# A change to a kernel

A Trainium2 kernel in raw Bass. Each change is traced through the code before it is run; then its result is given, and at the end why.

## The inputs

The reference program's inputs, by name, type and shape:

~~~text
L0_attn_x: float32 [16, 512, 256]
L0_attn_Wq: float32 [512, 256]
L0_attn_Wkv_down: float32 [64, 256]
L0_attn_Wk_up: float32 [512, 64]
L0_attn_Wv_up: float32 [512, 64]
L0_attn_Wo: float32 [256, 512]
L0_ffn_w_gate: float32 [704, 256]
L0_ffn_w_up: float32 [704, 256]
L0_ffn_w_down: float32 [256, 704]
~~~

## The kernel

This version passes the check below. Parts that the changes do not touch are left out, as marked.

~~~python
from contextlib import ExitStack
import concourse.bass as bass
from concourse import mybir
ALU = mybir.AluOpType
ACT = mybir.ActivationFunctionType
AX = mybir.AxisListType
F32 = mybir.dt.float32
F32R = mybir.dt.float32r
U32 = mybir.dt.uint32
P = 128
BLOCK = 16
EXPONENT = 0x7F800000
MAGIC = 1.5 * 2.0 ** 22
LEAST_SCALE = 1e-12
SHRINK = 1.0 + 2.0 ** -22
LN_EPS = 1e-5
SCALE_STEPS = 4
ROUND_STEPS = 3
class At:
    def __init__(self, c, k=0, i=None):
        self.c, self.k, self.i = c, k, i
    def plus(self, d):
        return At(self.c + d, self.k, self.i)
    def over(self, n):
        return At(self.c // n, self.k // n, self.i)
    def times(self, n, d=0):
        return At(self.c * n + d, self.k * n, self.i)
    def value(self):
        return self.c if self.i is None else self.i * self.k + self.c
    def n(self, per=1, add=0):
        return self.times(per, add).value()
    def any(self, per=1, add=0):
        return self.i is not None or self.c * per + add > 0
    def within(self, n):
        return self.i is not None or 0 <= self.c < n
def transformer_layer(nc, x, Wq, Wkv_down, Wk_up, Wv_up, Wo, w_gate, w_up, w_down, out):
    B, T, D = x.shape
    R = Wkv_down.shape[0]
    HD = Wq.shape[0]
    DH = 64
    H = HD // DH
    I = w_gate.shape[0]
    PAIRS = H // 2
    QH = 4
    CH = T // P
    KD = D // P
    HALF = I // 2
    IB = [(a, min(P, HALF - a)) for a in range(0, HALF, P)]
    NB = len(IB)
    SLOTS = B * H
    assert R == DH == 64 and H == 2 * CH and T == 512 and KD == 2 and HALF % BLOCK == 0 and NB == 3
    assert B % 2 == 0 and B >= 6
    with ExitStack() as ctx:
        def sb(name, shape, dt=F32):
            return ctx.enter_context(nc.sbuf_tensor(name, shape, dt))
        def sem(name):
            return ctx.enter_context(nc.semaphore(name))
        x_in = sb("x_in", [P, 2, CH, D])
        acc = sb("acc", [P, 2, CH, D])
        xn = sb("xn", [P, 2, D])
        xq = sb("xq", [P, 2, D])
        xt_hi = sb("xt_hi", [P, 2, 2 * KD, T], F32R)
        xt_lo = sb("xt_lo", [P, 2, 2 * KD, T], F32R)
        lat = sb("lat", [P, 2, T], F32R)
        lat1 = sb("lat1", [R + 1, 2, T], F32R)
        lat_tok = sb("lat_tok", [P, 2, CH, P], F32R)
        lat_tok_lo = sb("lat_tok_lo", [P, 2, CH, R], F32R)
        q_hi = sb("q_hi", [P, QH, T], F32R)
        q_lo = sb("q_lo", [R + 1, QH, T], F32R)
        with nc.sbuf_tensor("weights_in", [P, (2 * CH + 2) * T], F32) as stage:
            pflat = stage[:, :]
        probs = sb("probs", [P, 2, T])
        probs_hi = sb("probs_hi", [P, CH, T], F32R)
        probs_lo = sb("probs_lo", [P, CH, T], F32R)
        raw = sb("raw", [P, 2, T])
        inv_b = sb("inv_b", [R, 2, T])
        on = sb("on", [P, T])
        on_hi = sb("on_hi", [P, PAIRS, T], F32R)
        on_lo = sb("on_lo", [P, PAIRS, T], F32R)
        hid = sb("hid", [P, 2, HALF])
        hq = sb("hq", [P, 2, NB * P])
        ht_hi = sb("ht_hi", [P, 2, NB, P], F32R)
        ht_lo = sb("ht_lo", [P, 2, NB, P], F32R)
        h_norm = sb("h_norm", [P, HALF])
        x_norm = sb("x_norm", [P, D])
        NBH, NBX = HALF // BLOCK, D // BLOCK
        h_small = sb("h_small", [P, 2, 4, NBH])
        x_small = sb("x_small", [P, 2, 4, NBX])
        wgu_hi = sb("wgu_hi", [P, KD, 2 * I], F32R)
        wgu_lo = sb("wgu_lo", [P, KD, 2 * I], F32R)
# ... lines 91 to 101 left out
        den = sb("den", [32, 2, T // 32])
        inv_den = sb("inv_den", [32, 2, T // 32])
        stats = sb("stats", [P, 2, 6])
        mean_var = sb("mean_var", [P, 2, 2])
        rstd = sb("rstd", [P, 2, 2])
        minus_half = sb("minus_half", [P, 1])
        inv_rows = nc.dram_tensor("inv_rows", (2, T), F32).ap()
        aflat = acc[:, :, :, :].rearrange("p a b c -> p (a b c)")
        NR = -(-I // P)
# ... lines 111 to 123 left out
        def psum(name):
            return ctx.enter_context(nc.psum_tensor(name, [P, 512], F32))
        mx = [psum("mx0"), psum("mx1")]
        st = [psum("st0"), psum("st1")]
        po = psum("po")
        m0, m1, m2 = psum("m0"), psum("m1"), psum("m2")
        x_loaded = [[sem(f"x_loaded{b}{c}") for c in range(CH)] for b in range(2)]
# ... lines 131 to 144 left out
        x_norm_done = sem("x_norm_done")
        x_round = sem("x_round")
        x_grid = sem("x_grid")
        xq_done = sem("xq_done")
        stats_step = sem("stats_step")
        rstd_step = sem("rstd_step")
        xn_done = sem("xn_done")
        xt_psum = sem("xt_psum")
# ... lines 153 to 170 left out
        exp_done = sem("exp_done")
        p_lo_pool = sem("p_lo_pool")
        p_lo_dve = sem("p_lo_dve")
        pv_done = sem("pv_done")
        raw_done = sem("raw_done")
        den_moved = sem("den_moved")
        inv_done = sem("inv_done")
        inv_stored = sem("inv_stored")
        inv_spread = sem("inv_spread")
        on_done = sem("on_done")
# ... lines 181 to 189 left out
        h_round = sem("h_round")
        h_grid = sem("h_grid")
        hq_done = sem("hq_done")
        ht_psum = sem("ht_psum")
# ... lines 194 to 200 left out
        def next_chunk(t):
            s = t.over(H)
            n = s.plus(1).times(CH, t.c % H)
            return n if t.c % H < CH and n.within(B * CH) else None
        def norm_chunk(t):
            return next_chunk(t.plus(1))
        def q_pair(t):
            m = t.plus(3).over(2)
            return m if t.c % 2 and m.within(B * PAIRS) else None
        def lat_seq(t):
            s = t.over(H).plus(1)
            return s if t.c % H == 4 and s.within(B) else None
        def ltok_seq(t):
            s = t.over(H).plus(1)
            return s if t.c % H == 5 and s.within(B) else None
        def wov_half(t):
            s = t.over(H).plus(-1)
            m = s.times(2, t.c % H - 3)
            return m if t.c % H in (3, 4) and m.within(B * 2) else None
        def gu_slot(t):
            return t if t.within(SLOTS) else None
        def last_m0(t):
            return wov_half(t.plus(-1))
        LEAD = [At(c) for c in range(-H - 1, 0)]
        TAIL = [At(SLOTS + c) for c in range(5)]
        def lead_slots(slot):
            for t in LEAD:
                slot(t)
        def all_slots(eng, slot):
            for c in range(2 * H):
                slot(At(c))
            with eng.Fori(1, B // 2 - 1) as i:
                for c in range(2 * H):
                    slot(At(c, 2 * H, i))
            for c in range(SLOTS - 2 * H, SLOTS):
                slot(At(c))
            for t in TAIL:
                slot(t)
        def early_jobs():
            yield ("lat", None, P, KD * P, wl_hi[:, :, :].rearrange("p k c -> p (k c)"),
                   wl_lo[:, :, :].rearrange("p k c -> p (k c)"), 1.0)
            for k in range(KD):
                yield ("qk", k, P, H * R, wqk_hi[:, k, :], wqk_lo[:, k, :], DH ** -0.5)
            for m in range(0, PAIRS, 2):
                yield ("wo_t", m, P, 2 * D, wo_t[:, m:m + 2, :].rearrange("p a d -> p (a d)"), None, 1.0)
            for m in range(0, PAIRS, 2):
                yield ("ov", m, P, 2 * D, wov_hi[:, m:m + 2, :].rearrange("p a d -> p (a d)"),
                       wov_lo[:, m:m + 2, :].rearrange("p a d -> p (a d)"), 1.0)
        def late_jobs():
            for w, off in ((gate_w, 0), (up_w, I)):
                for n in range(0, NR, 4):
                    for k in range(KD):
                        rows = min(4 * P, I - n * P)
                        a = off + n * P
                        yield ("gu", (w, k, n, rows), P, rows, wgu_hi[:, k, a:a + rows], wgu_lo[:, k, a:a + rows], 1.0)
            for j in range(2):
                for n, (a, w) in enumerate(IB):
                    yield ("down", (j * HALF + a, w), w, D, wd_hi[0:w, j, n, :], wd_lo[0:w, j, n, :], 0.5)
        spare = aflat[:, (NR + 1) * D:(NR + 1) * D + 8 * NBH].rearrange("p (r k b) -> p r k b", r=2, k=4)
        w_small = [h_small[:, 0, :, :], h_small[:, 1, :, :], spare[:, 0, :, :], spare[:, 1, :, :]]
        def w_set(n):
            return h_norm if n % 2 == 0 else on
        EARLY = list(early_jobs())
        JOBS = EARLY + list(late_jobs())
        WBANKS = [st[0], st[1], po, m0]
        LOWS = [sum(job[5] is not None for job in JOBS[:n]) for n in range(len(JOBS) + 1)]
        def lead_work(t):
            i = t.c + H + 1
            quants = (min(2 * i, len(WQUANT)), min(2 * i + 2, len(WQUANT)))
            ends = [0, 0, 0, 0, 1, 1, 1, 1, 1]
            late = [0, 0, 0, 0, 4, 6, 8, 8, len(JOBS) - len(EARLY)]
            last = [ends[n] * len(EARLY) + late[n] * ends[n] for n in range(H + 1)]
            return range(*quants), range(last[i - 1] if i else 0, last[i])
        WQUANT = []
        for w in (gate_w, up_w):
            WQUANT += [(w[:, n, :], min(P, I - n * P), D) for n in range(NR)]
        for n in range(KD):
            WQUANT += [(down_w[:, n, j * HALF:(j + 1) * HALF], P, HALF) for j in range(2)]
        block = ctx.enter_context(nc.Block())
        @block.sync
        def _(sp):
            def load_x(s, c):
                if s.i is None and s.c == 1 and c == 0:
                    sp.wait_ge(w_psum, len(EARLY))
                if s.i is None and s.c >= 2:
                    sp.wait_ge(down_taken, s.plus(-2).n(H, 2 * c + 1))
                sp.dma_start(x_in[:, s.c % 2, c, :], x[s.value(), c * P:(c + 1) * P, :]).then_inc(x_loaded[s.c % 2][c], 16)
            load_x(At(0), 0)
            full = (I // P) * P
            for n, (dst, src) in enumerate(((gate_w, w_gate), (up_w, w_up))):
                sp.dma_start(dst[:, 0:I // P, :], src[0:full, :].rearrange("(n p) d -> p n d", p=P)).then_inc(f_loaded[n], 16)
                sp.dma_start(dst[0:I - full, I // P, :], src[full:I, :]).then_inc(f_loaded[n], 16)
            for c in range(1, CH):
                load_x(At(0), c)
            sp.dma_start(wq_w, Wq.rearrange("(n p) d -> p n d", p=P)).then_inc(w_loaded, 16)
            sp.dma_start(wo_w, Wo.rearrange("(n p) e -> p n e", p=P)).then_inc(w_loaded, 16)
            for u in range(2):
                sp.dma_start(latw[u * R:(u + 1) * R, :], Wkv_down).then_inc(w_loaded, 16)
            sp.wait_ge(zeroed, 1)
            for u in range(2):
                for dst, src in ((wk_bd, Wk_up), (wv_bd, Wv_up)):
                    sp.dma_start(dst[u * DH:(u + 1) * DH, :, u * R:(u + 1) * R],
                                 src.rearrange("(n u p) r -> u p n r", u=2, p=DH)[u]).then_inc(w_loaded, 16)
            sp.dma_start(down_w, w_down.rearrange("(n p) i -> p n i", p=P)).then_inc(f_loaded[2], 16)
            def slot(t):
                u = t.plus(1)
                if u.within(SLOTS):
                    sp.wait_ge(neg_done, u.n(1, 1))
                    sp.dma_start(q_lo[R:R + 1, u.c % QH, :].bitcast(F32), neg_max[:, u.c % 2, :].bitcast(F32)).then_inc(neg_placed[u.c % 2], 16)
                u = t.plus(-3)
                if u.within(SLOTS):
                    sp.wait_ge(inv_stored, u.n(16, 16))
                    sp.dma_start(inv_b[:, u.c % 2, :], inv_rows[u.c % 2:u.c % 2 + 1, :].broadcast_to([R, T])).then_inc(inv_spread, 16)
                u = t.plus(-2)
                if u.within(SLOTS):
                    sp.wait_ge(raw_done, u.n(1, 1))
                    sp.dma_start(den[:, u.c % 2, :], raw[R:R + 1, u.c % 2, :]).then_inc(den_moved, 16)
                    sp.wait_ge(inv_done, u.n(1, 1))
                    sp.dma_start(inv_rows[u.c % 2].rearrange("(p j) -> p j", p=32), inv_den[:, u.c % 2, :]).then_inc(inv_stored, 16)
                m = wov_half(t)
                if m is not None:
                    s, j = m.over(2), m.c % 2
                    if t.i is None:
                        sp.wait_ge(out_done, m.n(1, 1))
                    sp.dma_start(out[s.value(), j * 2 * P:(j + 1) * 2 * P, :].rearrange("(c p) d -> p c d", p=P),
                                 acc[:, s.c % 2, 2 * j:2 * j + 2, :]).then_inc(out_stored[s.c % 2][j], 16)
                s = t.plus(-2).over(H).plus(2)
                if t.c % 2 == 0 and s.plus(-1).within(B - 1):
                    load_x(s, (t.c - 2) % H // 2)
            lead_slots(slot)
            all_slots(sp, slot)
            for b in range(2):
                for j in range(2):
                    sp.wait_ge(out_stored[b][j], 16 * B // 2)
        @block.gpsimd
        def _(pool):
            pool.memset(pflat[:, NR * D + KD * I:NR * D + KD * I + 2 * PAIRS * P], 0.0).then_inc(zeroed, 1)
            pool.memset(ident[:, :], 0.0).then_inc(const_ready, 1)
# ... lines 339 to 342 left out
            def blocks(ap):
                return ap.rearrange("p (b e) -> p b e", e=BLOCK)
            def times_blocks(dst, src, per_block):
                rows, cols = src.shape
                return pool.tensor_tensor(blocks(dst), blocks(src),
                                          per_block.unsqueeze(2).broadcast_to([rows, cols // BLOCK, BLOCK]), ALU.mult)
            def weight_norm(q):
                w, rows, cols = WQUANT[q]
                if q >= 2:
                    pool.wait_ge(wq_done, q - 1)
                pool.wait_ge(w_scales, SCALE_STEPS * (q + 1))
                times_blocks(w_set(q)[0:rows, 0:cols], w[0:rows, :], w_small[q % 4][0:rows, 3, 0:cols // BLOCK]).then_inc(w_norm_done, 1)
            def weights(t, half):
                for q in lead_work(t)[0][half:half + 1]:
                    w, rows, cols = WQUANT[q]
                    if q == 0:
                        weight_norm(0)
                    if q + 1 < len(WQUANT):
                        weight_norm(q + 1)
                    ratio = w_set(q)[0:rows, 0:cols]
                    pool.wait_ge(w_round, ROUND_STEPS * (q + 1))
                    pool.tensor_tensor(ratio, ratio, hid[0:rows, q % 2, 0:cols], ALU.subtract).then_inc(w_grid, 1)
                    pool.wait_ge(w_grid, q + 1)
                    times_blocks(w[0:rows, :], ratio, w_small[q % 4][0:rows, 1, 0:cols // BLOCK]).then_inc(wq_done, 1)
            def probs_low(t, kc):
                if t.within(SLOTS):
                    pool.wait_ge(exp_done, t.n(CH, kc + 1))
                    if t.any(CH, kc + 1 - CH):
                        pool.wait_ge(pv_done, t.n(CH, kc + 1 - CH))
                    pool.tensor_tensor(probs_lo[:, kc, :], probs[:, kc % 2, :], probs_hi[:, kc, :].bitcast(F32),
                                       ALU.subtract).then_inc(p_lo_pool, 1)
            def slot(t):
                u = t.plus(-3)
                if u.within(SLOTS):
                    v, m = u.c % 2, u.over(2)
                    pool.wait_ge(inv_spread, u.n(16, 16))
                    if m.any():
                        pool.wait_ge(on_hi_done, m.n())
                    if m.any():
                        pool.wait_ge(on_lo_done, m.n())
                    if v and t.within(SLOTS):
                        pool.wait_ge(hq_done, t.n())
                        pool.wait_ge(p_lo_pool, t.n(CH - 1))
                    elif v:
                        pool.wait_ge(hq_done, SLOTS)
                        pool.wait_ge(p_lo_pool, SLOTS * (CH - 1))
                    if v and norm_chunk(t.plus(-1)) is not None:
                        pool.wait_ge(xq_done, norm_chunk(t.plus(-1)).n(1, 1))
                    pool.tensor_tensor(on[v * R:(v + 1) * R, :], raw[0:R, v, :], inv_b[:, v, :], ALU.mult).then_inc(on_done, 1)
                    if v:
                        pool.wait_ge(on_done, u.n(1, 1))
                n = norm_chunk(t)
                if n is not None:
                    pool.wait_ge(stats_step, n.n(4, 4))
                    pool.tensor_tensor(rstd[:, n.c % 2, 1:2], rstd[:, n.c % 2, 0:1], minus_half[:, :],
                                       ALU.pow).then_inc(rstd_step, 1)
                if t.i is None and t.c < 0:
                    weights(t, 0)
                probs_low(t, 0)
                if t.within(SLOTS):
                    if t.any():
                        pool.wait_ge(hq_done, t.n())
                    pool.wait_ge(h_scales, t.n(SCALE_STEPS, SCALE_STEPS))
                    times_blocks(h_norm[:, :], hid[:, t.c % 2, :], h_small[:, t.c % 2, 3, :]).then_inc(h_norm_done, 1)
                probs_low(t, 1)
                if n is not None:
                    if n.any():
                        pool.wait_ge(xq_done, n.n())
                    pool.wait_ge(x_scales, n.n(SCALE_STEPS, SCALE_STEPS))
                    times_blocks(x_norm[:, :], xn[:, n.c % 2, :], x_small[:, n.c % 2, 3, :]).then_inc(x_norm_done, 1)
                if t.i is None and t.c < 0:
                    weights(t, 1)
                if t.within(SLOTS):
                    pool.wait_ge(h_round, t.n(ROUND_STEPS, ROUND_STEPS))
                    if t.any(1, -1):
                        pool.wait_ge(ht_psum, t.n(1, -1))
                    pool.tensor_tensor(h_norm[:, :], h_norm[:, :], hid[:, t.c % 2, :], ALU.subtract).then_inc(h_grid, 1)
                    pool.wait_ge(h_grid, t.n(1, 1))
                    times_blocks(hq[:, t.c % 2, 0:HALF], h_norm[:, :], h_small[:, t.c % 2, 1, :]).then_inc(hq_done, 1)
                probs_low(t, 2)
                if u.within(SLOTS) and u.c % 2:
                    m = u.over(2)
                    pool.wait_ge(on_hi_done, m.n(1, 1))
                    if m.over(PAIRS).any(2):
                        pool.wait_ge(wov_psum, m.over(PAIRS).n(2))
                    pool.tensor_tensor(on_lo[:, m.c % PAIRS, :], on[:, :], on_hi[:, m.c % PAIRS, :].bitcast(F32),
                                       ALU.subtract).then_inc(on_lo_done, 1)
                if n is not None:
                    pool.wait_ge(x_round, n.n(ROUND_STEPS, ROUND_STEPS))
                    if n.any(1, -1):
                        pool.wait_ge(xt_psum, n.n(1, -1))
                    pool.tensor_tensor(x_norm[:, :], x_norm[:, :], xq[:, n.c % 2, :], ALU.subtract).then_inc(x_grid, 1)
                    pool.wait_ge(x_grid, n.n(1, 1))
                    times_blocks(xq[:, n.c % 2, :], x_norm[:, :], x_small[:, n.c % 2, 1, :]).then_inc(xq_done, 1)
            lead_slots(slot)
            all_slots(pool, slot)
        @block.scalar
        def _(act):
            def jobs(numbers):
                for n in numbers:
                    _, _, rows, cols, hi, _, factor = JOBS[n]
                    act.wait_ge(w_psum, n + 1)
                    act.activation(hi, WBANKS[n % 4][0:rows, 0:cols], ACT.Copy, scale=factor).then_inc(w_hi_done, 1)
            def slot(t):
                def exp(kc):
                    if t.within(SLOTS):
                        act.wait_ge(st_psum, t.n(CH, kc + 1))
                        if t.any(CH, kc + 1 - CH):
                            act.wait_ge(pv_done, t.n(CH, kc + 1 - CH))
                        act.activation(probs_hi[:, kc, :], st[kc % 2][:, :], ACT.Exp).then_inc(exp_hi_done, 1)
                        if kc == 1 and t.any():
                            act.wait_ge(p_lo_dve, t.n())
                        elif kc != 1 and t.any(CH - 1, kc // 2 + kc // 3):
                            act.wait_ge(p_lo_pool, t.n(CH - 1, kc // 2 + kc // 3))
                        act.activation(probs[:, kc % 2, :], st[kc % 2][:, :], ACT.Exp).then_inc(exp_done, 1)
                if t.within(SLOTS):
                    act.wait_ge(gate_psum, t.n(1, 1))
                    if t.any(1, -1):
                        act.wait_ge(h_grid, t.n(1, -1))
                    act.activation(hid[:, t.c % 2, :], m0[:, 0:HALF], ACT.Tanh, scale=0.5).then_inc(tanh_done, 1)
                u = t.plus(1)
                if u.within(SLOTS):
                    act.wait_ge(mt_psum, u.n(1, 1))
                    if u.over(2).any(16):
                        act.wait_ge(neg_placed[u.c % 2], u.over(2).n(16))
                    act.activation(neg_max[:, u.c % 2, :], m2[0:CH, 0:P], ACT.Copy, scale=-1.0).then_inc(neg_done, 1)
                u = t.plus(-2)
                if u.within(SLOTS):
                    act.wait_ge(ht_psum, u.n(1, 1))
                    act.activation(ht_hi[:, u.c % 2, :, :], m2[:, 0:NB * P].rearrange("p (k q) -> p k q", k=NB),
                                   ACT.Copy).then_inc(ht_hi_done, 1)
# ... lines 474 to 476 left out
                if u.within(SLOTS):
                    act.wait_ge(pv_done, u.n(CH, CH))
                    if u.any(1, -1):
                        act.wait_ge(on_done, u.n(1, -1))
                    act.activation(raw[:, u.c % 2, :], po[:, :], ACT.Copy).then_inc(raw_done, 1)
                exp(2)
                exp(3)
# ... lines 484 to 498 left out
                if n is not None:
                    c, b = n.c % CH, n.over(CH).c % 2
                    act.wait_ge(xt_psum, n.n(1, 1))
                    act.activation(xt_hi[:, b, :, c * P:(c + 1) * P], m2[:, :].rearrange("p (k q) -> p k q", k=2 * KD),
                                   ACT.Copy).then_inc(xt_hi_done, 1)
# ... lines 504 to 509 left out
                if u.within(SLOTS) and u.c % 2:
                    m = u.over(2)
                    act.wait_ge(on_done, u.n(1, 1))
                    if m.over(PAIRS).any(2):
                        act.wait_ge(wov_psum, m.over(PAIRS).n(2))
# ... lines 515 to 520 left out
        def _(dve):
            def scales(src, small, step, done):
                rows, cols = src.shape
                b = src.rearrange("p (b e) -> p b e", e=BLOCK)
                least = 2 * LEAST_SCALE if step is h_scales else LEAST_SCALE
                dve.tensor_reduce(small[:, 0, :], b, AX.X, ALU.max, apply_absolute_value=True).then_inc(step, 1)
                dve.wait_ge(step, done.n(SCALE_STEPS, 1))
                dve.tensor_scalar(small[:, 2, :], small[:, 0, :], SHRINK / 6.0, SHRINK * least, ALU.mult, ALU.max).then_inc(step, 1)
                dve.tensor_scalar(small[:, 1, :], small[:, 0, :], 1.0 / 6.0, least, ALU.mult, ALU.max).then_inc(step, 1)
                dve.wait_ge(step, done.n(SCALE_STEPS, 2))
                dve.reciprocal(small[:, 3, :], small[:, 2, :]).then_inc(step, 1)
            def to_grid(a, e, step, done):
                dve.tensor_scalar(e.bitcast(U32), a.bitcast(U32), EXPONENT, None, ALU.bitwise_and).then_inc(step, 1)
                dve.wait_ge(step, done.n(ROUND_STEPS, 1))
                dve.tensor_scalar(e, e, 1.0, MAGIC, ALU.max, ALU.mult).then_inc(step, 1)
                dve.wait_ge(step, done.n(ROUND_STEPS, 2))
                dve.tensor_tensor(a, a, e, ALU.add).then_inc(step, 1)
            def jobs(numbers):
                for n in numbers:
                    _, _, rows, cols, hi, lo, factor = JOBS[n]
                    if lo is not None:
                        dve.wait_ge(w_hi_done, n + 1)
                        dve.scalar_tensor_tensor(lo, WBANKS[n % 4][0:rows, 0:cols], factor, hi.bitcast(F32),
                                                 ALU.mult, ALU.subtract).then_inc(w_lo_done, 1)
            def max_rows(t, qc):
                u = t.plus(2)
                if u.within(SLOTS):
                    dve.wait_ge(mx_psum, u.n(CH, qc + 1))
                    dve.tensor_reduce(row_max[:, u.c % 2, qc:qc + 1], mx[qc % 2][:, :], AX.X, ALU.max).then_inc(mx_taken, 1)
            def weight_scales(q):
                w, rows, cols = WQUANT[q]
                if q in (0, NR, 2 * NR):
                    dve.wait_ge(f_loaded[q // NR], 16 * (2 if q < 2 * NR else 1))
                if q >= 4:
                    dve.wait_ge(wq_done, q - 3)
                scales(w[0:rows, :], w_small[q % 4][0:rows, :, 0:cols // BLOCK], w_scales, At(q))
            def weights(t, half):
                for q in lead_work(t)[0][half:half + 1]:
                    w, rows, cols = WQUANT[q]
                    for a in range(q + 2 if q else 0, min(q + 3, len(WQUANT))):
                        weight_scales(a)
                    dve.wait_ge(w_norm_done, q + 1)
                    if q >= 2:
                        dve.wait_ge(w_grid, q - 1)
                    to_grid(w_set(q)[0:rows, 0:cols], hid[0:rows, q % 2, 0:cols], w_round, At(q))
            def slot(t):
                n = norm_chunk(t)
                if n is not None:
                    s, c, b = n.over(CH), n.c % CH, n.c % 2
                    chunk = x_in[:, s.c % 2, c, :]
                    dve.wait_ge(x_loaded[s.c % 2][c], s.over(2).n(16, 16))
                    dve.bn_stats(stats[:, b, :], chunk).then_inc(stats_step, 1)
                    dve.wait_ge(stats_step, n.n(4, 1))
                    dve.memset(rstd[:, b, 0:1], LN_EPS).then_inc(stats_step, 1)
                    dve.bn_aggr(mean_var[:, b, :], stats[:, b, :]).then_inc(stats_step, 1)
                    dve.wait_ge(stats_step, n.n(4, 3))
                    dve.tensor_tensor(rstd[:, b, 0:1], mean_var[:, b, 1:2], rstd[:, b, 0:1], ALU.add).then_inc(stats_step, 1)
                if t.i is None and t.c < 0:
                    weights(t, 0)
                if t.within(SLOTS):
                    h = hid[:, t.c % 2, :]
                    dve.wait_ge(tanh_done, t.n(1, 1))
                    dve.scalar_tensor_tensor(h, h, 1.0, m0[:, 0:HALF], ALU.add, ALU.mult).then_inc(silu_done, 1)
                    dve.wait_ge(up_psum, t.n(1, 1))
                    dve.wait_ge(silu_done, t.n(1, 1))
                    dve.tensor_tensor(h, h, m1[:, 0:HALF], ALU.mult).then_inc(hid_done, 1)
                max_rows(t, 0)
                max_rows(t, 1)
                u = t.plus(-2)
                if u.within(SLOTS):
                    dve.wait_ge(ht_hi_done, u.n(1, 1))
                    dve.tensor_tensor(ht_lo[:, u.c % 2, :, :], m2[:, 0:NB * P].rearrange("p (k q) -> p k q", k=NB),
                                      ht_hi[:, u.c % 2, :, :].bitcast(F32), ALU.subtract).then_inc(ht_lo_done, 1)
                if t.within(SLOTS):
                    dve.wait_ge(hid_done, t.n(1, 1))
                    if t.any(1, -1):
                        dve.wait_ge(hq_done, t.n(1, -1))
                    scales(h, h_small[:, t.c % 2, :, :], h_scales, t)
                max_rows(t, 2)
                max_rows(t, 3)
                if u.within(SLOTS):
                    s, c, j = u.over(H), u.c % H // 2, u.c % 2
                    a = acc[:, s.c % 2, c, :]
                    dve.wait_ge(down_psum, u.n(1, 1))
                    if j:
                        dve.wait_ge(down_taken, u.n())
                        before = a
                    else:
                        if s.over(2).any(16):
                            dve.wait_ge(out_stored[s.c % 2][c // 2], s.over(2).n(16))
                        before = x_in[:, s.c % 2, c, :]
                    dve.tensor_tensor(a, m0[:, 0:D], before, ALU.add).then_inc(down_taken, 1)
                if n is not None:
                    dve.wait_ge(rstd_step, n.n(1, 1))
                    if n.any(1, -1):
                        dve.wait_ge(xt_psum, n.n(1, -1))
                    dve.tensor_scalar(xn[:, b, :], chunk, mean_var[:, b, 0:1], rstd[:, b, 1:2],
                                      ALU.subtract, ALU.mult).then_inc(xn_done, 1)
                    dve.wait_ge(xn_done, n.n(1, 1))
                    if n.any(1, -1):
                        dve.wait_ge(xq_done, n.n(1, -1))
                    scales(xn[:, b, :], x_small[:, b, :, :], x_scales, n)
                if t.within(SLOTS):
                    dve.wait_ge(h_norm_done, t.n(1, 1))
                    to_grid(h_norm[:, :], hid[:, t.c % 2, :], h_round, t)
                s = lat_seq(t)
                if s is not None:
                    dve.wait_ge(lat_hi_done, s.n(2, 1))
                    low = lat[R:P, s.c % 2, :]
                    dve.tensor_tensor(low, m1[R:P, :], low.bitcast(F32), ALU.subtract).then_inc(lat_lo_done, 1)
                m = q_pair(t)
                if m is not None:
                    for v in range(2):
                        h = 2 * m.c % QH + v
                        dve.wait_ge(q_hi_done, m.n(4, 2 * v + 2))
                        dve.tensor_tensor(q_lo[0:R, h, :], m1[v * R:(v + 1) * R, :], q_hi[v * R:(v + 1) * R, h, :].bitcast(F32),
                                          ALU.subtract).then_inc(q_lo_done, 1)
                if t.i is None and t.c < 0:
                    weights(t, 1)
                m = wov_half(t)
                if m is not None:
                    s, j = m.over(2), m.c % 2
                    a = acc[:, s.c % 2, 2 * j:2 * j + 2, :].rearrange("p c d -> p (c d)")
                    dve.wait_ge(wov_psum, m.n(1, 1))
                    dve.wait_ge(down_taken, s.n(H, H))
                    dve.tensor_tensor(a, m0[:, :], a, ALU.add).then_inc(out_done, 1)
                m = next_chunk(t)
                if m is not None:
                    c, v = m.c % CH, m.over(CH).c % 2
                    dve.wait_ge(xt_hi_done, m.n(1, 1))
                    dve.tensor_tensor(xt_lo[:, v, :, c * P:(c + 1) * P], m2[:, :].rearrange("p (k q) -> p k q", k=2 * KD),
                                      xt_hi[:, v, :, c * P:(c + 1) * P].bitcast(F32), ALU.subtract).then_inc(xt_lo_done, 1)
                s = ltok_seq(t)
                if s is not None:
                    dve.wait_ge(ltok_part, s.n(1, 1))
                    dve.tensor_copy(lat_tok_lo[:, s.c % 2, :, :],
                                    m2[:, :].rearrange("p (c r) -> p c r", c=CH)[:, :, R:P]).then_inc(ltok_done, 1)
                u = t.plus(-2)
                if u.within(SLOTS):
                    dve.wait_ge(den_moved, u.n(16, 16))
                    if u.any(16, -16):
                        dve.wait_ge(inv_stored, u.n(16, -16))
                    dve.reciprocal(inv_den[:, u.c % 2, :], den[:, u.c % 2, :]).then_inc(inv_done, 1)
                if t.within(SLOTS):
                    kc = CH - 1
                    dve.wait_ge(exp_done, t.n(CH, CH))
                    dve.tensor_tensor(probs_lo[:, kc, :], probs[:, kc % 2, :], probs_hi[:, kc, :].bitcast(F32),
                                      ALU.subtract).then_inc(p_lo_dve, 1)
                if n is not None:
                    dve.wait_ge(x_norm_done, n.n(1, 1))
                    to_grid(x_norm[:, :], xq[:, n.c % 2, :], x_round, n)
            dve.memset(lat1[R:R + 1, :, :].bitcast(F32), 1.0).then_inc(ones_ready, 1)
            dve.memset(hq[:, :, HALF:NB * P], 0.0).then_inc(ones_ready, 1)
            dve.memset(lat_tok[:, :, :, R:P].bitcast(F32), 1.0).then_inc(ones_ready, 1)
            dve.memset(wd_hi[:, :, NB - 1, :].bitcast(F32), 0.0).then_inc(ones_ready, 1)
            dve.memset(wd_lo[:, :, NB - 1, :].bitcast(F32), 0.0).then_inc(ones_ready, 1)
            for t in LEAD:
                js = lead_work(t)[1]
                jobs(js)
                slot(t)
            all_slots(dve, slot)
        @block.tensor
        def _(pe):
            def limbs(dst, terms):
                ms = [m for lh, ll, rh, rl in terms for m in ((lh, rh), (lh, rl), (ll, rh))]
                for n, (a, b) in enumerate(ms):
                    last = pe.matmul(dst, a, b, start=(n == 0), stop=(n == len(ms) - 1))
                return last
            QUANTS = {}
            for n, job in enumerate(JOBS):
                if job[0] == "gu":
                    w, _, a, rows = job[1]
                    QUANTS[n] = (NR if w is up_w else 0) + a + -(-rows // P)
                elif job[0] == "down":
                    QUANTS[n] = len(WQUANT)
            def jobs(numbers):
# ... lines 697 to 734 left out
            def m1_free(t):
                if q_pair(t) is not None:
                    pe.wait_ge(q_hi_done, q_pair(t).n(4, 4))
                    pe.wait_ge(q_lo_done, q_pair(t).n(2, 2))
                elif lat_seq(t) is not None:
                    pe.wait_ge(lat_hi_done, lat_seq(t).n(2, 2))
                    pe.wait_ge(lat_lo_done, lat_seq(t).n(1, 1))
                elif t.within(SLOTS):
                    pe.wait_ge(hid_done, t.n(1, 1))
            def m2_free(t):
                if next_chunk(t) is not None:
                    pe.wait_ge(xt_hi_done, next_chunk(t).n(1, 1))
                    pe.wait_ge(xt_lo_done, next_chunk(t).n(1, 1))
                elif ltok_seq(t) is not None:
                    pe.wait_ge(ltok_part, ltok_seq(t).n(1, 1))
                    pe.wait_ge(ltok_done, ltok_seq(t).n(1, 1))
                elif t.plus(-2).within(SLOTS):
                    pe.wait_ge(ht_hi_done, t.n(1, -1))
                    pe.wait_ge(ht_lo_done, t.n(1, -1))
                elif t.plus(1).within(SLOTS):
                    pe.wait_ge(neg_done, t.n(1, 2))
            def query_scores(t, qc):
                u = t.plus(2)
                if u.within(SLOTS):
                    s, m = u.over(H), u.over(2)
                    if qc == 0:
                        pe.wait_ge(q_hi_done, m.n(4, 2 * (u.c % 2) + 2))
                        pe.wait_ge(lat_hi_done, s.n(2, 2))
                        pe.wait_ge(lat_lo_done, s.n(1, 1))
                    if u.any(CH, qc - 1):
                        pe.wait_ge(mx_taken, u.n(CH, qc - 1))
                    pe.matmul(mx[qc % 2][:, :], q_hi[:, u.c % QH, qc * P:(qc + 1) * P], lat[:, s.c % 2, :],
                              start=True, stop=True).then_inc(mx_psum, 1)
            def turn_hidden(t):
                u = t.plus(-2)
                if u.within(SLOTS):
                    if t.plus(1).within(SLOTS):
                        pe.wait_ge(neg_done, t.n(1, 2))
                    else:
                        m2_free(t.plus(-1))
                    pe.wait_ge(hq_done, u.n(1, 1))
                    for k in range(NB):
                        last = pe.transpose(m2[:, k * P:(k + 1) * P], hq[:, u.c % 2, k * P:(k + 1) * P], ident[:, :])
                    last.then_inc(ht_psum, 1)
            def key_scores(t, kc):
                if t.within(SLOTS):
                    s, h = t.over(H), t.c % QH
                    if kc == 0:
                        pe.wait_ge(q_lo_done, t.n(1, 1))
                        pe.wait_ge(neg_placed[t.c % 2], t.over(2).n(16, 16))
                    if t.any(CH, kc - 1):
                        pe.wait_ge(exp_done, t.n(CH, kc - 1))
                    keys = slice(kc * P, (kc + 1) * P)
                    pe.matmul(st[kc % 2][:, :], lat[:, s.c % 2, keys], q_hi[:, h, :], start=True, stop=False)
                    pe.matmul(st[kc % 2][:, :], lat1[:, s.c % 2, keys], q_lo[:, h, :], start=False, stop=True).then_inc(st_psum, 1)
            def weigh(t, n):
                u, kc = (t.plus(-1), n + 2) if n < 2 else (t, n - 2)
                if u.within(SLOTS):
                    s = u.over(H)
                    if kc == 0:
                        if u.any():
                            pe.wait_ge(raw_done, u.n())
                        pe.wait_ge(ltok_done, s.n(1, 1))
                    pe.wait_ge(exp_done, u.n(CH, kc + 1))
                    pe.matmul(po[:, :], lat_tok[:, s.c % 2, kc, :], probs_hi[:, kc, :], start=(kc == 0), stop=False)
                    pe.matmul(po[0:R, :], lat_tok_lo[:, s.c % 2, kc, :], probs_hi[:, kc, :], start=False, stop=False)
                    if kc < CH - 1:
                        pe.wait_ge(p_lo_pool, u.n(CH - 1, kc + 1))
                    else:
                        pe.wait_ge(p_lo_dve, u.n(1, 1))
                    pe.matmul(po[:, :], lat_tok[:, s.c % 2, kc, :], probs_lo[:, kc, :],
                              start=False, stop=(kc == CH - 1)).then_inc(pv_done, 1)
            def slot(t):
                if t.within(SLOTS):
                    s, c, j = t.over(H), t.c % H // 2, t.c % 2
                    b, tok = s.c % 2, slice(c * P, (c + 1) * P)
                    if wov_half(t.plus(-1)) is not None:
                        pe.wait_ge(out_done, wov_half(t.plus(-1)).n(1, 1))
                    if t.any(1, -2):
                        pe.wait_ge(down_taken, t.n(1, -2))
# ... lines 815 to 892 left out
                if n is not None:
                    pe.wait_ge(xn_done, n.n(1, 1))
                    pe.wait_ge(xq_done, n.n(1, 1))
                    for v, src in enumerate((xn, xq)):
                        for k in range(KD):
                            last = pe.transpose(m2[:, (v * KD + k) * P:(v * KD + k + 1) * P],
                                                src[:, n.c % 2, k * P:(k + 1) * P], ident[:, :])
                    last.then_inc(xt_psum, 1)
                if s is not None:
                    pe.wait_ge(lat_lo_done, s.n(1, 1))
# ... lines 903 to 915 left out
_INS = ['L0_attn_x', 'L0_attn_Wq', 'L0_attn_Wkv_down', 'L0_attn_Wk_up', 'L0_attn_Wv_up', 'L0_attn_Wo',
        'L0_ffn_w_gate', 'L0_ffn_w_up', 'L0_ffn_w_down']
def kernel(**inputs):
# ... lines 919 to 924 left out
    for name in _INS:
        a = _np.ascontiguousarray(inputs[name])
        arrays[f"in_{name}_dram"] = a
        args.append(nc.dram_tensor(f"in_{name}_dram", a.shape, _mybir.dt.from_np(a.dtype), kind="ExternalInput").ap())
    shape = inputs['L0_attn_x'].shape
    out = nc.dram_tensor("out_dram", shape, _mybir.dt.float32, kind="ExternalOutput").ap()
# ... lines 931 to 933 left out
~~~

## The check

Each version is built for the chip and then run in the instruction-level simulator with its race detector on. The run must end, and the outputs must be finite and agree with the reference within bounds. A version can fail by a data race, a semaphore race, a deadlock, NaN or inf, wrong values, a read of memory that it has not written, or a refusal by the build. The simulator fills memory that was never written with NaN and refuses most reads of bytes that still belong to an earlier tile.

## Change 1, to the kernel above

~~~diff
--- before.py
+++ after.py
@@ -67,9 +67,9 @@
         lat_tok_lo = sb("lat_tok_lo", [P, 2, CH, R], F32R)
         q_hi = sb("q_hi", [P, QH, T], F32R)
         q_lo = sb("q_lo", [R + 1, QH, T], F32R)
-        with nc.sbuf_tensor("weights_in", [P, (2 * CH + 2) * T], F32) as stage:
+        with nc.sbuf_tensor("weights_in", [P, 3 * CH * T], F32) as stage:
             pflat = stage[:, :]
-        probs = sb("probs", [P, 2, T])
+        probs = sb("probs", [P, CH, T])
         probs_hi = sb("probs_hi", [P, CH, T], F32R)
         probs_lo = sb("probs_lo", [P, CH, T], F32R)
         raw = sb("raw", [P, 2, T])
@@ -222,7 +222,7 @@
         def last_m0(t):
             return wov_half(t.plus(-1))
         LEAD = [At(c) for c in range(-H - 1, 0)]
-        TAIL = [At(SLOTS + c) for c in range(5)]
+        TAIL = [At(SLOTS + c) for c in range(6)]
         def lead_slots(slot):
             for t in LEAD:
                 slot(t)
@@ -303,30 +303,31 @@
                                  src.rearrange("(n u p) r -> u p n r", u=2, p=DH)[u]).then_inc(w_loaded, 16)
             sp.dma_start(down_w, w_down.rearrange("(n p) i -> p n i", p=P)).then_inc(f_loaded[2], 16)
             def slot(t):
+                u = t.plus(-2)
+                if u.within(SLOTS):
+                    sp.wait_ge(raw_done, u.n(1, 1))
+                    sp.dma_start(den[:, u.c % 2, :], raw[R:R + 1, u.c % 2, :]).then_inc(den_moved, 16)
                 u = t.plus(1)
                 if u.within(SLOTS):
                     sp.wait_ge(neg_done, u.n(1, 1))
                     sp.dma_start(q_lo[R:R + 1, u.c % QH, :].bitcast(F32), neg_max[:, u.c % 2, :].bitcast(F32)).then_inc(neg_placed[u.c % 2], 16)
-                u = t.plus(-3)
-                if u.within(SLOTS):
-                    sp.wait_ge(inv_stored, u.n(16, 16))
-                    sp.dma_start(inv_b[:, u.c % 2, :], inv_rows[u.c % 2:u.c % 2 + 1, :].broadcast_to([R, T])).then_inc(inv_spread, 16)
                 u = t.plus(-2)
                 if u.within(SLOTS):
-                    sp.wait_ge(raw_done, u.n(1, 1))
-                    sp.dma_start(den[:, u.c % 2, :], raw[R:R + 1, u.c % 2, :]).then_inc(den_moved, 16)
                     sp.wait_ge(inv_done, u.n(1, 1))
                     sp.dma_start(inv_rows[u.c % 2].rearrange("(p j) -> p j", p=32), inv_den[:, u.c % 2, :]).then_inc(inv_stored, 16)
-                m = wov_half(t)
+                m = wov_half(t.plus(-1))
                 if m is not None:
                     s, j = m.over(2), m.c % 2
                     if t.i is None:
                         sp.wait_ge(out_done, m.n(1, 1))
                     sp.dma_start(out[s.value(), j * 2 * P:(j + 1) * 2 * P, :].rearrange("(c p) d -> p c d", p=P),
                                  acc[:, s.c % 2, 2 * j:2 * j + 2, :]).then_inc(out_stored[s.c % 2][j], 16)
-                s = t.plus(-2).over(H).plus(2)
-                if t.c % 2 == 0 and s.plus(-1).within(B - 1):
-                    load_x(s, (t.c - 2) % H // 2)
+                s = t.plus(-3).over(H).plus(2)
+                if t.c % 2 and s.plus(-1).within(B - 1):
+                    load_x(s, (t.c - 3) % H // 2)
+                if u.within(SLOTS):
+                    sp.wait_ge(inv_stored, u.n(16, 16))
+                    sp.dma_start(inv_b[:, u.c % 2, :], inv_rows[u.c % 2:u.c % 2 + 1, :].broadcast_to([R, T])).then_inc(inv_spread, 16)
             lead_slots(slot)
             all_slots(sp, slot)
             for b in range(2):
@@ -369,7 +370,7 @@
                     pool.wait_ge(exp_done, t.n(CH, kc + 1))
                     if t.any(CH, kc + 1 - CH):
                         pool.wait_ge(pv_done, t.n(CH, kc + 1 - CH))
-                    pool.tensor_tensor(probs_lo[:, kc, :], probs[:, kc % 2, :], probs_hi[:, kc, :].bitcast(F32),
+                    pool.tensor_tensor(probs_lo[:, kc, :], probs[:, kc, :], probs_hi[:, kc, :].bitcast(F32),
                                        ALU.subtract).then_inc(p_lo_pool, 1)
             def slot(t):
                 u = t.plus(-3)
@@ -381,16 +382,31 @@
                     if m.any():
                         pool.wait_ge(on_lo_done, m.n())
                     if v and t.within(SLOTS):
-                        pool.wait_ge(hq_done, t.n())
                         pool.wait_ge(p_lo_pool, t.n(CH - 1))
                     elif v:
-                        pool.wait_ge(hq_done, SLOTS)
                         pool.wait_ge(p_lo_pool, SLOTS * (CH - 1))
-                    if v and norm_chunk(t.plus(-1)) is not None:
-                        pool.wait_ge(xq_done, norm_chunk(t.plus(-1)).n(1, 1))
+                        if t.c > SLOTS:
+                            pool.wait_ge(hq_done, SLOTS)
+                            pool.wait_ge(on_done, u.n())
                     pool.tensor_tensor(on[v * R:(v + 1) * R, :], raw[0:R, v, :], inv_b[:, v, :], ALU.mult).then_inc(on_done, 1)
                     if v:
                         pool.wait_ge(on_done, u.n(1, 1))
+                w = t.plus(-1)
+                if w.within(SLOTS):
+                    pool.wait_ge(h_round, w.n(ROUND_STEPS, ROUND_STEPS))
+                    if w.any(1, -1):
+                        pool.wait_ge(ht_psum, w.n(1, -1))
+                    pool.tensor_tensor(h_norm[:, :], h_norm[:, :], hid[:, w.c % 2, :], ALU.subtract).then_inc(h_grid, 1)
+                    pool.wait_ge(h_grid, w.n(1, 1))
+                    times_blocks(hq[:, w.c % 2, 0:HALF], h_norm[:, :], h_small[:, w.c % 2, 1, :]).then_inc(hq_done, 1)
+                n = norm_chunk(w)
+                if n is not None:
+                    pool.wait_ge(x_round, n.n(ROUND_STEPS, ROUND_STEPS))
+                    if n.any(1, -1):
+                        pool.wait_ge(xt_psum, n.n(1, -1))
+                    pool.tensor_tensor(x_norm[:, :], x_norm[:, :], xq[:, n.c % 2, :], ALU.subtract).then_inc(x_grid, 1)
+                    pool.wait_ge(x_grid, n.n(1, 1))
+                    times_blocks(xq[:, n.c % 2, :], x_norm[:, :], x_small[:, n.c % 2, 1, :]).then_inc(xq_done, 1)
                 n = norm_chunk(t)
                 if n is not None:
                     pool.wait_ge(stats_step, n.n(4, 4))
@@ -412,13 +428,6 @@
                     times_blocks(x_norm[:, :], xn[:, n.c % 2, :], x_small[:, n.c % 2, 3, :]).then_inc(x_norm_done, 1)
                 if t.i is None and t.c < 0:
                     weights(t, 1)
-                if t.within(SLOTS):
-                    pool.wait_ge(h_round, t.n(ROUND_STEPS, ROUND_STEPS))
-                    if t.any(1, -1):
-                        pool.wait_ge(ht_psum, t.n(1, -1))
-                    pool.tensor_tensor(h_norm[:, :], h_norm[:, :], hid[:, t.c % 2, :], ALU.subtract).then_inc(h_grid, 1)
-                    pool.wait_ge(h_grid, t.n(1, 1))
-                    times_blocks(hq[:, t.c % 2, 0:HALF], h_norm[:, :], h_small[:, t.c % 2, 1, :]).then_inc(hq_done, 1)
                 probs_low(t, 2)
                 if u.within(SLOTS) and u.c % 2:
                     m = u.over(2)
@@ -427,13 +436,6 @@
                         pool.wait_ge(wov_psum, m.over(PAIRS).n(2))
                     pool.tensor_tensor(on_lo[:, m.c % PAIRS, :], on[:, :], on_hi[:, m.c % PAIRS, :].bitcast(F32),
                                        ALU.subtract).then_inc(on_lo_done, 1)
-                if n is not None:
-                    pool.wait_ge(x_round, n.n(ROUND_STEPS, ROUND_STEPS))
-                    if n.any(1, -1):
-                        pool.wait_ge(xt_psum, n.n(1, -1))
-                    pool.tensor_tensor(x_norm[:, :], x_norm[:, :], xq[:, n.c % 2, :], ALU.subtract).then_inc(x_grid, 1)
-                    pool.wait_ge(x_grid, n.n(1, 1))
-                    times_blocks(xq[:, n.c % 2, :], x_norm[:, :], x_small[:, n.c % 2, 1, :]).then_inc(xq_done, 1)
             lead_slots(slot)
             all_slots(pool, slot)
         @block.scalar
@@ -450,11 +452,11 @@
                         if t.any(CH, kc + 1 - CH):
                             act.wait_ge(pv_done, t.n(CH, kc + 1 - CH))
                         act.activation(probs_hi[:, kc, :], st[kc % 2][:, :], ACT.Exp).then_inc(exp_hi_done, 1)
-                        if kc == 1 and t.any():
+                        if kc == CH - 1 and t.any():
                             act.wait_ge(p_lo_dve, t.n())
-                        elif kc != 1 and t.any(CH - 1, kc // 2 + kc // 3):
-                            act.wait_ge(p_lo_pool, t.n(CH - 1, kc // 2 + kc // 3))
-                        act.activation(probs[:, kc % 2, :], st[kc % 2][:, :], ACT.Exp).then_inc(exp_done, 1)
+                        elif kc < CH - 1 and t.any(CH - 1, kc + 2 - CH):
+                            act.wait_ge(p_lo_pool, t.n(CH - 1, kc + 2 - CH))
+                        act.activation(probs[:, kc, :], st[kc % 2][:, :], ACT.Exp).then_inc(exp_done, 1)
                 if t.within(SLOTS):
                     act.wait_ge(gate_psum, t.n(1, 1))
                     if t.any(1, -1):
@@ -565,16 +567,6 @@
                     to_grid(w_set(q)[0:rows, 0:cols], hid[0:rows, q % 2, 0:cols], w_round, At(q))
             def slot(t):
                 n = norm_chunk(t)
-                if n is not None:
-                    s, c, b = n.over(CH), n.c % CH, n.c % 2
-                    chunk = x_in[:, s.c % 2, c, :]
-                    dve.wait_ge(x_loaded[s.c % 2][c], s.over(2).n(16, 16))
-                    dve.bn_stats(stats[:, b, :], chunk).then_inc(stats_step, 1)
-                    dve.wait_ge(stats_step, n.n(4, 1))
-                    dve.memset(rstd[:, b, 0:1], LN_EPS).then_inc(stats_step, 1)
-                    dve.bn_aggr(mean_var[:, b, :], stats[:, b, :]).then_inc(stats_step, 1)
-                    dve.wait_ge(stats_step, n.n(4, 3))
-                    dve.tensor_tensor(rstd[:, b, 0:1], mean_var[:, b, 1:2], rstd[:, b, 0:1], ALU.add).then_inc(stats_step, 1)
                 if t.i is None and t.c < 0:
                     weights(t, 0)
                 if t.within(SLOTS):
@@ -591,11 +583,26 @@
                     dve.wait_ge(ht_hi_done, u.n(1, 1))
                     dve.tensor_tensor(ht_lo[:, u.c % 2, :, :], m2[:, 0:NB * P].rearrange("p (k q) -> p k q", k=NB),
                                       ht_hi[:, u.c % 2, :, :].bitcast(F32), ALU.subtract).then_inc(ht_lo_done, 1)
+                if u.within(SLOTS):
+                    dve.wait_ge(den_moved, u.n(16, 16))
+                    if u.any(16, -16):
+                        dve.wait_ge(inv_stored, u.n(16, -16))
+                    dve.reciprocal(inv_den[:, u.c % 2, :], den[:, u.c % 2, :]).then_inc(inv_done, 1)
                 if t.within(SLOTS):
                     dve.wait_ge(hid_done, t.n(1, 1))
                     if t.any(1, -1):
                         dve.wait_ge(hq_done, t.n(1, -1))
                     scales(h, h_small[:, t.c % 2, :, :], h_scales, t)
+                if n is not None:
+                    s, c, b = n.over(CH), n.c % CH, n.c % 2
+                    chunk = x_in[:, s.c % 2, c, :]
+                    dve.wait_ge(x_loaded[s.c % 2][c], s.over(2).n(16, 16))
+                    dve.bn_stats(stats[:, b, :], chunk).then_inc(stats_step, 1)
+                    dve.wait_ge(stats_step, n.n(4, 1))
+                    dve.memset(rstd[:, b, 0:1], LN_EPS).then_inc(stats_step, 1)
+                    dve.bn_aggr(mean_var[:, b, :], stats[:, b, :]).then_inc(stats_step, 1)
+                    dve.wait_ge(stats_step, n.n(4, 3))
+                    dve.tensor_tensor(rstd[:, b, 0:1], mean_var[:, b, 1:2], rstd[:, b, 0:1], ALU.add).then_inc(stats_step, 1)
                 max_rows(t, 2)
                 max_rows(t, 3)
                 if u.within(SLOTS):
@@ -655,16 +662,10 @@
                     dve.wait_ge(ltok_part, s.n(1, 1))
                     dve.tensor_copy(lat_tok_lo[:, s.c % 2, :, :],
                                     m2[:, :].rearrange("p (c r) -> p c r", c=CH)[:, :, R:P]).then_inc(ltok_done, 1)
-                u = t.plus(-2)
-                if u.within(SLOTS):
-                    dve.wait_ge(den_moved, u.n(16, 16))
-                    if u.any(16, -16):
-                        dve.wait_ge(inv_stored, u.n(16, -16))
-                    dve.reciprocal(inv_den[:, u.c % 2, :], den[:, u.c % 2, :]).then_inc(inv_done, 1)
                 if t.within(SLOTS):
                     kc = CH - 1
                     dve.wait_ge(exp_done, t.n(CH, CH))
-                    dve.tensor_tensor(probs_lo[:, kc, :], probs[:, kc % 2, :], probs_hi[:, kc, :].bitcast(F32),
+                    dve.tensor_tensor(probs_lo[:, kc, :], probs[:, kc, :], probs_hi[:, kc, :].bitcast(F32),
                                       ALU.subtract).then_inc(p_lo_dve, 1)
                 if n is not None:
                     dve.wait_ge(x_norm_done, n.n(1, 1))
~~~

### Trace

1. Hunks in order.
 - `weights_in` grows from 10\*T to 12\*T floats and `probs` from 2 to CH=4 planes.
 - `TAIL` grows from 5 slots to 6.
 - SP slot: the `den` DMA goes first, the `inv_b` spread moves from u=t-3 to the end of slot t with u=t-2, the `out` store runs one slot later, and `load_x` shifts from even t to odd t.
 - Pool: `probs` is indexed by kc, two waits before the v=1 `on` multiply go, and the `hq` and `xq` finishes move to the start of the next slot.
 - ACT: the waits in `exp` are rewritten.
 - DVE: the reciprocal moves up after `ht_lo`, and `bn_stats` moves down after the h scales.

2. Space. `probs` + `probs_hi` + `probs_lo` is 3\*CH\*T = 12\*512 floats, exactly the new stage, so no later tensor is pushed into the staged weights. Growth is 4096 bytes per partition. Lines 91-101 hide allocations, so the total cannot be formed.

3. Does ACT overwrite `probs[kc]` too early? For kc=0, `t.n(CH - 1, kc + 2 - CH)` is 3t-2, which covers kc=0 of head t-1. kc=1 gives 3t-1 and kc=2 gives 3t. kc=3 waits for `p_lo_dve` at t. Each is the exact reader of that plane. `any` skips only head 0, where no reader exists.

4. h finish, w=t-1. Pool slot t waits for `h_round` 3(w+1), raised by DVE `to_grid` in slot t-1. It then writes `hq[w%2]` after `ht_psum` ≥ w-1, so head w-2 is transposed. The following `h_norm` write waits for `hq_done` ≥ t, met by the instruction just issued. ACT tanh for slot t waits for `h_grid` ≥ t-1, so `hid[t%2]` of head t-2 is read. PE turns u=t-2 with `hq_done` ≥ t-1, produced in pool slot t-1. DVE scales needs `hq_done` ≥ t-1, also slot t-1. No cycle arises; w=SLOTS-1 runs at t=SLOTS.

5. x finish. `norm_chunk(w)` equals `next_chunk(t)`. At t=-9 it is None; at t=-8 it is chunk 0, normalized at t=-9. `x_round` comes from the last item of DVE slot t-1, which needs `exp_done` of head t-1 and no pool work of slot t. DVE rewrites `xq[n%2]` only after its `xt_psum` ≥ n-1 and `xq_done` ≥ n-1 waits. The new pool order puts the finish of n-1 before the `x_norm` write of n.

6. Removed waits before the v=1 `on` multiply. The old slot could end with `xq`; the new slot ends with `probs_low(t,2)`, since `on_lo` falls in slots with u odd and the next slot then has v=0. The kept `p_lo_pool` ≥ 3t drains that last instruction, and each Q7 core is in order, so earlier ones are drained too. At t=SLOTS the last one is still p_lo. At t=SLOTS+2 the guard `t.c > SLOTS` adds `hq_done` SLOTS and `on_done` u. The operands `raw` and `inv_b` are unaffected.

7. DVE early reciprocal in slot t needs `den_moved(t-2)`. SP issues that first in slot t after `raw_done(t-2)`. ACT's raw head is chosen in hidden lines 474-476; `raw_done` ≥ u before kc=0 on PE fits head t-1 in ACT slot t. SP slot t-1 needs `neg_done(t)`, `inv_done(t-3)` and `out_done` of DVE slot t-2, all earlier. No circular wait shows.

8. `load_x` inside the Fori has no `down_taken` wait, since `s.i is None` is false. For odd t it refills the chunk read by head t-3. That add runs in DVE slot t-1, before the reciprocal of slot t, and SP waited for `inv_done(t-2)`. Numbers: t=-5,-3,-1,1 load sequence 1 chunks 0-3; chunk 3 is first read at t=2. t=9 loads sequence 2 chunk 3, used at t=10. `len(EARLY)` jobs finish in lead slot -5, where the first load waits.

9. `out` in the loop also lacks `out_done`. The store at t serves `wov_half(t-1)`, and its DVE add in slot t-1 precedes the same reciprocal. The last one needs (t-1)=SLOTS+4, so t=SLOTS+5, which the sixth TAIL slot supplies.

10. `inv_b[u%2]` reuse: the spread of u follows `raw_done(u)`, and raw waited for `on_done` ≥ u-1, so head u-2 has been consumed. The same chain protects `inv_rows` and `raw`. At the end of the SP slot `u` is still t-2.

11. Can `inv_spread` be met by a mixture? The spreads of h and h+1 now issue in slots h+2 and h+3. In the main part, `h_norm_done` before the old reciprocal tied h+1 to `on(h)`; the early reciprocal loses that tie. Without another tie, the pool wait 16(h+1) could count increments of spread h+1.

12. Testing that suspicion: spread h is issued before the `inv_rows` store of h+1, and SP waits for `inv_stored` 16(h+2) before issuing spread h+1. The Trainium skill, in "DMA: Bandwidth & Descriptors", says each engine's semaphore write lands only after every earlier write from that engine. The store has outer dim 32 and the spread 64, so both use all 16 engines. A full store count therefore means spread h's data and increments have landed, closing the mixture on the chip. A detector modelling queues more weakly could still object; the last old tail heads had the same shape, with no printed `on_done` tie.

13. Other shared counts. `den` of u+1 issues only after `inv_done(u)`, so DVE has passed its `den_moved` wait. `inv_stored` is waited by SP each slot. `neg_placed` keeps its two semaphores.

14. Moved `bn_stats`: `s, c, b, chunk` are set before the u block rebinds only `s, c, j`, so the later `xn` line uses the right `chunk` and `b`. Pool's `stats_step` wait depends on DVE work needing nothing later from pool slot t.

15. Weighing. No certain fault appears. The riskiest item is the earlier spread on the single `inv_spread`, closed by `sp.wait_ge(inv_stored, u.n(16, 16))` with strongly ordered increments. Remaining doubts are that reliance and the 4 KiB of growth. The expectation is a pass.

Verdict before the run: it passes the check (chance of passing: 73 in 100).

### Result

The version deadlocked.

~~~text
DeadlockException: Deadlock detected!
simulate(): machine quiescent with 35 timeline(s) still parked — deadlock:
  core 0 I-2434: parked on SemWait { wait: SyncWait { sync_type: semaphore, id: 131, ant_name: Some("xt_psum"), wait_mode: sem_ge_imm, wait_value: Some(1), wait_reg: None }, receive_overhead_ns: 8 }
  core 0 I-4595: parked on SemWait { wait: SyncWait { sync_type: semaphore, id: 116, ant_name: Some("w_norm_done"), wait_mode: sem_ge_imm, wait_value: Some(1), wait_reg: None }, receive_overhead_ns: 7 }
[cut]
~~~

## Trying a fix

The readable lines show one wait for `w_norm_done` 1 and another for `xt_psum` 1; the message is cut. In lead slot -9, `norm_chunk(t)` is chunk 0. The change moved DVE's `bn_stats` block below `weights(t, 0)`. DVE raises `w_scales` for items 0 to 2, then waits for `w_norm_done` 1. Only Pool's `weight_norm(0)` raises it, inside Pool's `weights(t, 0)`, but Pool first waits for `stats_step` 4, which DVE raises only after its own `weights(t, 0)`. Neither moves, so chunk 0 is never transposed and `xt_psum` stays 0; its waiter is likely ACT's `xt_hi` copy. Chunks 1 to 3 have the same order in slots -8 to -6. A repair can give both engines one order. Moving Pool's weight half before its `stats_step` wait does so in every lead slot and keeps the later `bn_stats`; moving DVE's half would put it behind more waits.

~~~diff
--- before.py
+++ after.py
@@ -409,10 +409,10 @@
                     times_blocks(xq[:, n.c % 2, :], x_norm[:, :], x_small[:, n.c % 2, 1, :]).then_inc(xq_done, 1)
                 n = norm_chunk(t)
+                if t.i is None and t.c < 0:
+                    weights(t, 0)
                 if n is not None:
                     pool.wait_ge(stats_step, n.n(4, 4))
                     pool.tensor_tensor(rstd[:, n.c % 2, 1:2], rstd[:, n.c % 2, 0:1], minus_half[:, :],
                                        ALU.pow).then_inc(rstd_step, 1)
-                if t.i is None and t.c < 0:
-                    weights(t, 0)
                 probs_low(t, 0)
                 if t.within(SLOTS):
~~~

Pool's weight half needs only `w_scales` and `w_round` from DVE's matching half, which now meets it; then statistics, `rstd_step` and `x_scales` follow in the same order on both engines. No count or space changes, and no weight buffer is shared with `rstd`. The deadlock came in the first lead slot, so everything later is untested: the removed Pool waits, the single `inv_spread` count and left-out PE order could still hide a second fault. A pass is more likely than not. Chance of passing: 69 in 100.

The patched version passed the check.

The run confirms that the new Pool order removes the deadlock under the check, and that no second fault showed behind it; the patched version was not run on a chip. The patch cures the fault and keeps the later `bn_stats`. In lead slots that have both, Pool's `pow` now follows the weight half. Only slot -9 closed the cycle: in slots -8 to -6 the order was the same, but the `w_norm_done` count for which DVE's first weight half waits is raised by Pool in the slot before. Another place is DVE, with the statistics above `weights(t, 0)`, which gives up that move. The forecast's "from DVE's matching half" is false for `w_scales` after weight 0: `weight_norm(q + 1)` uses scales from an earlier half.

## Why change 1 failed

The rule comes from the code: each stream obeys its own waits in program order, so two engines that exchange signals in both directions must pass their blocks in compatible orders. Before the change DVE raised its statistics ahead of its weight half, which matched Pool, where the `pow` stood ahead of the weight half. A chip would hang too (not run); the debugging page lists unsatisfiable semaphore waits as a cause of hangs.

The trace in hindsight. Step 14 went wrong. It says "Pool's `stats_step` wait depends on DVE work needing nothing later from pool slot t." The variable bindings were checked, but the calls that the moved block now follows were not. Writing the lists of DVE and Pool for t=-9 side by side, helpers opened, would have shown the cycle. Step 15's "No certain fault appears" falls with it: this one is met on every schedule, in the first slot.

Step 5 placed the normalization of chunk 0 at t=-9 but did not ask what else runs in that slot. The suspicion of steps 11 and 12 about the single `inv_spread` was closed in the trace, and the patched version passed with those lines unchanged.

To carry over. When a producer block is moved down inside one engine's slot, list every wait it now stands behind, including waits inside helpers that run only in lead slots, and check that no other engine must pass a wait on the moved block before raising them.
